# A change to a kernel

A Trainium2 kernel in Tile. Each change is traced through the code before it is run; then its result is given, and at the end why.

## The inputs

From the reference program:

~~~python
kernel_name = 'mk_recurrent_d1_jaxref_r4_19e06c'
def setup_inputs(seed: int=0):
    np.random.seed(seed)
    _w = jnp.asarray
    def _L0_attn_setup():
        import jax, jax.numpy as jnp
        import numpy as np
        EMBED_DIM = 256
        NUM_HEADS = 16
        CONTEXT = 250
        MAX_PERIOD = 10000.0
        HEAD_DIM = EMBED_DIM // NUM_HEADS
        def _apply_rope(q, k):
            B, H, T, D = q.shape
            ds = jnp.arange(D // 2, dtype=jnp.float32)
            freqs = jnp.exp(ds * (-np.log(MAX_PERIOD) * 2.0 / D))
            ts = jnp.arange(T, dtype=jnp.float32)
            ang = ts[:, None] * freqs[None, :]
            cos = jnp.cos(ang)
            sin = jnp.sin(ang)
            def rot(x):
                xr = x.reshape(B, H, T, D // 2, 2)
                xa, xb = (xr[..., 0], xr[..., 1])
                ya = xa * cos - xb * sin
                yb = xa * sin + xb * cos
                return jnp.stack([ya, yb], axis=-1).reshape(B, H, T, D)
            return (rot(q), rot(k))
        key = jax.random.key(seed)
        k1, k2, k3 = jax.random.split(key, 3)
        B, T = (2, 512)
        query = jax.random.normal(k1, (B, T, EMBED_DIM), jnp.float32)
        in_proj_w = jax.random.normal(k2, (3 * EMBED_DIM, EMBED_DIM), jnp.float32) * EMBED_DIM ** (-0.5)
        out_proj_w = jax.random.normal(k3, (EMBED_DIM, EMBED_DIM), jnp.float32) * EMBED_DIM ** (-0.5)
        return {'query': query, 'in_proj_w': in_proj_w, 'out_proj_w': out_proj_w}
    _L0_attn_in = _L0_attn_setup()
    def _L0_ffn_setup():
        import jax, jax.numpy as jnp
        import numpy as np
        import math
        D_IN = 256
        FEATURES = (1024, 1024, 256)
        BATCH, SEQ = (8, 512)
        def _conn_dense(kernel_bool, x):
            w = jnp.where(kernel_bool, jnp.float32(1.0), jnp.float32(-1.0))
            return x @ w
        key = jax.random.key(seed)
        kx, kk0, kk1, kk2 = jax.random.split(key, 4)
        x = jax.random.normal(kx, (BATCH, SEQ, D_IN), dtype=jnp.float32)
        k0 = jax.random.randint(kk0, (2 * D_IN, FEATURES[0]), 0, 2).astype(jnp.bool_)
        k1 = jax.random.randint(kk1, (FEATURES[0], FEATURES[1]), 0, 2).astype(jnp.bool_)
        k2 = jax.random.randint(kk2, (FEATURES[1], FEATURES[2]), 0, 2).astype(jnp.bool_)
        s0 = jnp.asarray(1.0 / math.sqrt(2 * D_IN), dtype=jnp.float32)
        s1 = jnp.asarray(1.0 / math.sqrt(FEATURES[0]), dtype=jnp.float32)
        s2 = jnp.asarray(1.0 / math.sqrt(FEATURES[1]), dtype=jnp.float32)
        return {'x': x, 'k0': k0, 'k1': k1, 'k2': k2, 's0': s0, 's1': s1, 's2': s2}
    _L0_ffn_in = _L0_ffn_setup()
    _d = {'L0_attn_query': _L0_attn_in['query'], 'L0_attn_in_proj_w': _L0_attn_in['in_proj_w'], 'L0_attn_out_proj_w': _L0_attn_in['out_proj_w'], 'L0_ffn_k0': _L0_ffn_in['k0'], 'L0_ffn_k1': _L0_ffn_in['k1'], 'L0_ffn_k2': _L0_ffn_in['k2'], 'L0_ffn_s0': _L0_ffn_in['s0'], 'L0_ffn_s1': _L0_ffn_in['s1'], 'L0_ffn_s2': _L0_ffn_in['s2']}
    _x0 = _d['L0_attn_query']
    _d['L0_attn_query'] = jax.random.normal(jax.random.fold_in(jax.random.key(seed), 1), (8, 512, 256), dtype=_x0.dtype)
    del _x0
    return _d
~~~

## The kernel

This version passes the check below.

~~~python
import heapq
import itertools
from contextlib import ExitStack
import concourse.bass as bass
import concourse.tile as tile
from concourse import mybir
from concourse.bass import ds, ts
from concourse.masks import make_identity
from concourse._compat import with_exitstack
F32 = mybir.dt.float32
F32R = mybir.dt.float32r
F16 = mybir.dt.float16
U8 = mybir.dt.uint8
AF = mybir.ActivationFunctionType
ALU = mybir.AluOpType
HEADS = 16
CONTEXT = 250
MAX_PERIOD = 10000.0
EPS = 1e-5
MASKED = -1e30
LEAST, MOST = 1e-20, 1e30
LEAST_VAR = 1e-11
X_SCALE, W1_SCALE = 2.0 ** 7, 2.0 ** -10
@with_exitstack
def tile_attention_times_gated_ffn(
    ctx: ExitStack,
    tc: tile.TileContext,
    x: bass.AP,
    w_qkv: bass.AP,
    w_o: bass.AP,
    k0: bass.AP,
    k1: bass.AP,
    k2: bass.AP,
    s: bass.AP,
    rope: bass.AP,
    out: bass.AP,
):
    nc = tc.nc
    P = 128
    B, T, E = x.shape
    H = HEADS
    D = E // H
    NT = T // P
    EC = E // P
    F0, F1 = k0.shape[1], k1.shape[1]
    NF0, NF1 = F0 // P, F1 // P
    SEEN = (CONTEXT + P) // 2 * 2
    WIN = 3 * P
    NG = H // 4
    assert CONTEXT <= 2 * P and D == 16 and EC == 2 and NT == 4 and NG == 4
    const = ctx.enter_context(tc.tile_pool(name="const", bufs=1))
    xpool = ctx.enter_context(tc.tile_pool(name="xpool", bufs=1))
    one = ctx.enter_context(tc.tile_pool(name="one", bufs=1))
    stacks = ctx.enter_context(tc.tile_pool(name="stacks", bufs=2))
    turned = ctx.enter_context(tc.tile_pool(name="turned", bufs=1))
    work = ctx.enter_context(tc.tile_pool(name="work", bufs=2))
    small = ctx.enter_context(tc.tile_pool(name="small", bufs=4))
    hpool = ctx.enter_context(tc.tile_pool(name="hpool", bufs=1))
    probs = ctx.enter_context(tc.tile_pool(name="probs", bufs=2))
    dram = ctx.enter_context(tc.tile_pool(name="dram", bufs=2, space=bass.MemoryType.DRAM))
    PSUM = bass.MemoryType.PSUM
    ps_s = ctx.enter_context(tc.tile_pool(name="ps_s", bufs=2, space=PSUM))
    ps_o = ctx.enter_context(tc.tile_pool(name="ps_o", bufs=1, space=PSUM))
    ps_m = ctx.enter_context(tc.tile_pool(name="ps_m", bufs=3, space=PSUM))
    xs = {}
    def load_x(b, t):
        xs[b, t] = xpool.tile([P, E], F32, tag=f"x{t}", name=f"x_{b}_{t}")
        queue = nc.scalar if b == 0 and t >= NT // 2 else nc.sync
        queue.dma_start(xs[b, t], x[b, ts(t, P), :])
    raw = ctx.enter_context(ExitStack())
    raw_pool = raw.enter_context(tc.tile_pool(name="raw", bufs=1))
    s_sb = const.tile([P, 5], F32, name="s_sb")
    first_half, second_half = s_sb[:, 3:4], s_sb[:, 4:5]
    wqkv_sb = const.tile([P, EC, 3 * E], F32, name="wqkv_sb")
    wo_sb = const.tile([P, EC, E], F32, name="wo_sb")
    rope_sb = const.tile([P, 2, T], F32, name="rope_sb")
    kb0 = raw_pool.tile([P, 2 * EC, F0], U8, name="kb0")
    kb1 = raw_pool.tile([P, NF0, F1], U8, name="kb1")
    kb2 = raw_pool.tile([P, NF1, E], U8, name="kb2")
    for t in range(NT):
        load_x(0, t)
    nc.scalar.dma_start(s_sb, s)
    nc.scalar.dma_start(wqkv_sb, w_qkv.rearrange("(c p) f -> p c f", p=P))
    nc.sync.dma_start(kb0, k0.rearrange("(c p) f -> p c f", p=P))
    nc.sync.dma_start(rope_sb, rope.rearrange("i p t -> p i t"))
    nc.scalar.dma_start(kb1, k1.rearrange("(c p) f -> p c f", p=P))
    nc.sync.dma_start(kb2, k2.rearrange("(c p) f -> p c f", p=P))
    nc.sync.dma_start(wo_sb, w_o.rearrange("(c p) f -> p c f", p=P))
    ident = const.tile([P, P], F32, name="ident")
    make_identity(nc, ident)
    ones = const.tile([P, NT], F32, name="ones")
    nc.gpsimd.memset(ones, 1.0)
    minus_half = const.tile([P, NT], F32, name="minus_half")
    nc.gpsimd.memset(minus_half, -0.5)
    v_pad = const.tile([P, NT, H // 2, 3, D], F32, name="v_pad")
    nc.gpsimd.memset(v_pad, 1.0)
    counts = const.tile([P, 3 * B], F32, name="counts")
    w0, w1, w2 = (
        {
            p: const.tile(shape, dt, name=f"w{i}{p}_sb")
            for p, dt in (("h", F16), ("l", F32R))
        }
        for i, shape in enumerate(([P, EC, F0], [P, NF0, F1], [P, NF1, E]))
    )
    sgn = const.tile([P, 3], F32, name="sgn")
    sgnx = const.tile([P, 1], F32, name="sgnx")
    sgn2 = const.tile([P, 3], F32, name="sgn2")
    sgnn = const.tile([P, 3], F32, name="sgnn")
    scales = const.tile([P, 2], F32, name="scales")
    def signs():
        nc.vector.tensor_scalar(sgn2, s_sb[:, 0:3], 0.0, None, ALU.is_gt)
        nc.vector.tensor_scalar(sgnn, s_sb[:, 0:3], 0.0, None, ALU.is_lt)
        nc.vector.tensor_tensor(sgn, sgn2, sgnn, ALU.subtract)
        nc.vector.tensor_scalar(sgnx, sgn[:, 0:1], X_SCALE, None, ALU.mult)
        nc.vector.tensor_scalar(sgn2, sgn, 2.0 * W1_SCALE, None, ALU.mult)
        nc.vector.tensor_scalar(sgnn, sgn, -W1_SCALE, None, ALU.mult)
    def make_w0(c):
        nc.vector.tensor_tensor(w0["h"][:, c], kb0[:, c], kb0[:, EC + c], ALU.subtract)
        nc.scalar.copy(w0["l"][:, c], w0["h"][:, c])
    def make_w1(f, p, engine):
        w, k = w1[p][:, :, ts(f, P)], kb1[:, :, ts(f, P)]
        if engine is nc.scalar:
            nc.scalar.activation(w, k, AF.Identity, bias=sgnn[:, 1:2], scale=sgn2[:, 1:2])
        else:
            engine.tensor_scalar(w, k, sgn2[:, 1:2], sgnn[:, 1:2], ALU.mult, ALU.add)
    def make_w2():
        for p in "hl":
            nc.gpsimd.tensor_scalar(w2[p], kb2, 2.0, -1.0, ALU.mult, ALU.add)
        mag = small.tile([P, 3], F32, tag="mag", name="mag")
        nc.vector.tensor_tensor(mag, s_sb[:, 0:3], sgn, ALU.mult)
        nc.vector.tensor_scalar(
            mag[:, 0:1], mag[:, 0:1], 8.0 / (X_SCALE * W1_SCALE), mag[:, 1:2],
            ALU.mult, ALU.mult,
        )
        nc.vector.tensor_tensor(scales[:, 0:1], mag[:, 0:1], s_sb[:, 2:3], ALU.mult)
        nc.vector.tensor_scalar(scales[:, 1:2], scales[:, 0:1], -1.0, None, ALU.mult)
    SEQ = 42.0
    L1, L2, L3 = 0.87, 3.45, 1.87
    states = {}
    def warm():
        pw = ps_m.tile([P, P], F32, tag="mm", name="warm")
        for n in range(16):
            nc.tensor.matmul(pw, ident, ident, start=(n == 0), stop=(n == 15))
    def run(pieces):
        clock, count_, due = 0.0, itertools.count(), []
        def follow(at, more):
            for delay, f in more if isinstance(more, list) else ():
                heapq.heappush(due, (at + delay, next(count_), f))
        for _, cost, f in sorted(pieces, key=lambda piece: piece[0]):
            while due and due[0][0] <= clock:
                at, _, g = heapq.heappop(due)
                follow(at, g())
            more = f()
            clock += cost
            follow(clock, more)
        while due:
            at, _, g = heapq.heappop(due)
            follow(at, g())
    def stats(b):
        st = states[b] = {}
        mv = small.tile([P, NT, 2], F32, tag="mv", name=f"mv_{b}")
        rstd = small.tile([P, NT], F32, tag="rstd", name=f"rstd_{b}")
        for t in range(NT):
            bn = small.tile([P, 6], F32, tag="bn", name=f"bn_{b}_{t}")
            nc.vector.bn_stats(bn, xs[b, t])
            nc.vector.bn_aggr(mv[:, t, :], bn)
        nc.vector.tensor_scalar(rstd, mv[:, :, 1], EPS, None, ALU.add)
        nc.gpsimd.tensor_tensor(rstd, rstd, minus_half, ALU.pow)
        nc.vector.scalar_tensor_tensor(
            mv[:, :, 1], mv[:, :, 1], LEAST_VAR, ones, ALU.is_ge, ALU.mult,
            accum_out=counts[:, 2 * B + b : 2 * B + b + 1],
        )
        st["mv"], st["rstd"] = mv, rstd
    def norm(b, t):
        st = states[b]
        xn = st["xn", t] = work.tile([P, E], F32, tag="xn", name=f"xn_{b}_{t}")
        nc.vector.tensor_scalar(
            xn, xs[b, t], st["mv"][:, t, 0:1], st["rstd"][:, t : t + 1],
            ALU.subtract, ALU.mult,
        )
    def turn_x(b, t, plain=False):
        st = states[b]
        xn = st.pop(("xn", t))
        if t == 0:
            st["xT"] = one.tile([P, EC, T], F32, tag="xT", name=f"xT_{b}")
            if plain:
                st["xp"] = one.tile([P, EC, T], F32, tag="xl", name=f"xp_{b}")
            else:
                for p, dt in (("h", F16), ("l", F32R)):
                    st["x" + p] = one.tile([P, EC, T], dt, tag="x" + p, name=f"x{p}_{b}")
        pt = ps_m.tile([P, EC, P], F32, tag="mm", name=f"xnT_ps_{b}_{t}")
        for c in range(EC):
            nc.tensor.transpose(pt[:, c, :], xn[:, ts(c, P)], ident)
        if plain:
            nc.vector.tensor_copy(st["xT"][:, :, ts(t, P)], pt)
            nc.scalar.mul(st["xp"][:, :, ts(t, P)], pt, sgnx)
            return
        hi, lo = (st["x" + p][:, :, ts(t, P)] for p in "hl")
        def parts_():
            xT = st["xT"][:, :, ts(t, P)]
            if b == 0:
                nc.scalar.copy(xT, pt)
            else:
                nc.vector.tensor_copy(xT, pt)
            nc.scalar.mul(hi, pt, sgnx)
        def low():
            nc.vector.scalar_tensor_tensor(lo, pt, sgnx, hi, ALU.mult, ALU.subtract)
        return [(0.0, parts_), (0.5, low)]
    def project_v(b, t):
        st = states[b]
        v = ps_m.tile([P, H // 2, 2, D], F32, tag="mm", name=f"v_ps_{b}_{t}")
        for c in range(EC):
            nc.tensor.matmul(
                v.rearrange("p n s d -> p (n s d)"),
                st["xT"][:, c, ts(t, P)],
                wqkv_sb[:, c, 2 * E :],
                start=(c == 0),
                stop=(c == EC - 1),
            )
        return [(0.0, lambda: nc.scalar.copy(v_pad[:, t, :, 0:3:2, :], v))]
    def project(b, what, part):
        st = states[b]
        col = E * "qk".index(what) + P * "ab".index(part)
        ps = ps_m.tile([P, T], F32, tag="mm", name=f"{what}{part}_ps_{b}")
        for c in range(EC):
            nc.tensor.matmul(
                ps, wqkv_sb[:, c, ds(col, P)], st["xT"][:, c, :],
                start=(c == 0), stop=(c == EC - 1),
            )
        m = turned.tile(
            [P, 2, T], F32, tag=f"m{part}", name=f"m_{what}{part}_{b}",
            bufs=2 if part == "a" else 1,
        )
        st[what, part] = m
        def times(i):
            nc.vector.tensor_tensor(
                m[:, i], ps, rope_sb[:, i if part == "a" else 1 - i], ALU.mult
            )
        def both():
            times(0)
            times(1)
            if part == "b":
                return [
                    (1.4, lambda: rotate(b, what)),
                    (4.0 if b else 7.0, lambda: split_hi(b, what)),
                    (5.1 if b else 8.2, lambda: split_lo(b, what)),
                ]
        return [(0.0, both)]
    def rotate(b, what):
        st = states[b]
        m, n = st[what, "a"], st.pop((what, "b"))
        for i, op in enumerate((ALU.subtract, ALU.add)):
            nc.gpsimd.tensor_tensor(m[:, i], m[:, i], n[:, i], op)
    def to_dram(b, what, part, tile_):
        st = states[b]
        for turn in range(2 if what == "q" else 1):
            if part == 0:
                st["dram", what, turn] = dram.tile(
                    [P, 4, T], F32, tag=f"{what}{turn}", name=f"d{what}{turn}_{b}"
                )
            nc.sync.dma_start(
                st["dram", what, turn][:, ds(2 * (part ^ turn), 2), :], tile_.bitcast(F32)
            )
    def split_hi(b, what):
        st = states[b]
        hi = st["hi"] = turned.tile([P, 2, T], F32R, tag="hi", name=f"{what}h_{b}")
        nc.scalar.copy(hi, st[what, "a"])
        to_dram(b, what, 0, hi)
    def split_lo(b, what):
        st = states[b]
        m = st.pop((what, "a"))
        lo = m.bitcast(F32R)
        nc.vector.tensor_tensor(lo, m, st["hi"].bitcast(F32), ALU.subtract)
        to_dram(b, what, 1, lo)
    def stack(b, g):
        st = states[b]
        for what in ("k0", "q0", "q1"):
            t = stacks.tile([P, T], F32R, tag=what, name=f"{what}_{b}_{g}")
            rows = st["dram", what[0], int(what[1])][32 * g : 32 * g + 32]
            nc.sync.dma_start(t.bitcast(F32), rows.rearrange("p n t -> (p n) t"))
            st[what, g] = t
    def prepare(b, plain=False):
        if b == 0:
            at = dict(stats=-40, norm=-38, x=-36, k=0, q=3, v=9.2)
            dx, dp, dv = 1.0, 1.5, 1.5
        else:
            at = dict(stats=9 if b > 1 else 12, norm=12.9, x=15, k=22, q=25, v=SEQ + 0.6)
            dx, dp, dv = 1.7, 1.5, 1.0
            at = {n: SEQ * (b - 1) + f for n, f in at.items()}
        out = [(at["stats"], 0, lambda: stats(b))]
        for t in range(NT):
            out += [
                (at["norm"] + dx * t, 0, lambda t=t: norm(b, t)),
                (at["x"] + dx * t, 0.25, lambda t=t: turn_x(b, t, plain)),
                (at["v"] + dv * t, 0.87, lambda t=t: project_v(b, t)),
            ]
        for what in "kq":
            out += [
                (at[what], 1.75, lambda w=what: project(b, w, "a")),
                (at[what] + dp, 1.75, lambda w=what: project(b, w, "b")),
            ]
        return out
    def layer(b, name, src, w, f, part=0, parts_=1, cols=slice(0, T)):
        st = states[b]
        nc_in = w["l"].shape[1]
        if f == 0 and part == 0 and cols.start == 0:
            for p, dt in (("h", F16), ("l", F32R)):
                st[name + p] = hpool.tile(
                    [P, NF0, T], dt, tag=f"{name}{p}", name=f"{name}{p}_{b}"
                )
        if part == 0:
            st["h"] = ps_m.tile([P, T], F32, tag="mm", name=f"h_ps_{b}_{f}")
        ph = st["h"][:, cols]
        of_both = [(p, c) for p in "hl" for c in range(nc_in)]
        n = len(of_both)
        for k in range(n * part // parts_, n * (part + 1) // parts_):
            p, c = of_both[k]
            nc.tensor.matmul(
                ph, w[p][:, c, ts(f, P)], st[src + p][:, c, cols],
                start=(k == 0), stop=(k == n - 1),
            )
        if part + 1 < parts_:
            return
        hi, lo = (st[name + p][:, f, cols] for p in "hl")
        def low():
            nc.vector.scalar_tensor_tensor(lo, ph, 0.0, hi, ALU.max, ALU.subtract)
        high = lambda: nc.scalar.activation(hi, ph, AF.Relu)
        return [(0.0, high), (0.6 if f + 1 < NF0 else 0.0, low)]
    def last(b, t, how):
        st = states[b]
        pz = ps_m.tile([P, E], F32, tag="mm", name=f"z_ps_{b}_{t}")
        if how == "at once":
            for c in range(NF1):
                nc.tensor.matmul(
                    pz, st["h2p"][:, c, ts(t, P)], w2["l"][:, c].bitcast(F32),
                    start=(c == 0), stop=(c == NF1 - 1),
                )
        else:
            for p in "hl":
                for c in range(NF1):
                    nc.tensor.matmul(
                        pz, st["h2" + p][:, c, ts(t, P)], w2[p][:, c],
                        start=(c == 0 and p == "h"), stop=(c == NF1 - 1 and p == "l"),
                    )
        gate = st["gate", t] = outs.tile([P, E], F32, tag=f"gate{t}", name=f"gate_{b}_{t}")
        if how == "final":
            den = denominator(b, t)
            def ends():
                nc.scalar.activation(den, pz, AF.Exp, scale=scales[:, 1:2])
                nc.vector.scalar_tensor_tensor(
                    gate, pz, scales[:, 0:1], st["att", t], ALU.mult, ALU.mult
                )
                return [(0.5, add)]
            def add():
                nc.scalar.activation(den, den, AF.Identity, bias=1.0)
                return [(0.4, final)]
            def final():
                nc.vector.reciprocal(den, den)
                nc.vector.tensor_tensor(gate, gate, den, ALU.mult)
                nc.vector.tensor_tensor(gate, gate, st["xr", t], ALU.add)
                nc.sync.dma_start(out[b, ts(t, P), :], gate)
            return [(0.0, ends)]
        def scale():
            nc.vector.tensor_scalar(gate, pz, scales[:, 0:1], None, ALU.mult)
            if how != "later":
                return [(0.5, lambda: gate_ready(b, t))]
        return [(0.0, scale)]
    def plain_ffn(b):
        st = states[b]
        for name, src, w in (("h1p", "xp", w0["l"]), ("h2p", "h1p", w1["l"])):
            h = st[name] = hpool.tile(
                [P, NF0, T], F32, tag=name[:2] + "l", name=f"{name}_{b}"
            )
            n = w.shape[1]
            for f in range(NF0):
                ps = ps_m.tile([P, T], F32, tag="mm", name=f"f_h_{b}_{f}")
                for c in range(n):
                    nc.tensor.matmul(
                        ps, w[:, c, ts(f, P)].bitcast(F32), st[src][:, c, :],
                        start=(c == 0), stop=(c == n - 1),
                    )
                nc.scalar.activation(h[:, f], ps, AF.Relu)
    def denominator(b, t):
        return work.tile([P, E], F32, tag="den", name=f"den_{b}_{t}")
    def gate_ready(b, t):
        st = states[b]
        gate, den = st["gate", t], denominator(b, t)
        nc.scalar.activation(den, gate, AF.Exp, scale=-1.0)
        def add():
            nc.gpsimd.tensor_scalar(den, den, 1.0, None, ALU.add)
            return [(0.9, invert_)]
        def invert_():
            nc.vector.reciprocal(den, den)
            return [(1.8, lambda: nc.gpsimd.tensor_tensor(gate, gate, den, ALU.mult))]
        return [(0.5, add)]
    HALF = NF1 * L2 / 2 + 2 * L3
    def last_at(b, t):
        if b + 1 < B:
            return SEQ * (b + 1) + 2 * L1 * (t + 1) + L3 * t
        half = t // 2
        return SEQ * b + NF0 * L1 + NT * L3 + HALF * (half + 1) - 2 * L3 + L3 * (t % 2)
    def late(b, t):
        if b + 1 == B:
            return SEQ * b + 40.0 + 0.9 * t
        return SEQ * (b + 1) + (31.0 + 3.5 * t if b + 2 < B else 18.0 + 2.5 * t)
    def finish_ffn(b, t, how):
        out = [(last_at(b, t), L3, lambda: last(b, t, how))]
        if how == "later":
            out.append((late(b, t) - 4.0, 0, lambda: gate_ready(b, t)))
        return out
    def ffn(b):
        now = SEQ * b + (NT * L3 if b == 0 else 0)
        out = []
        for f in range(NF0):
            out.append((now, L1, lambda f=f: layer(b, "h1", "x", w0, f)))
            now += L1
            if f % 2 and b > 0:
                now += L3
        if b + 1 == B:
            for half in range(2):
                cols = ts(half, T // 2)
                for f in range(NF1):
                    out.append((
                        now, L2 / 2,
                        lambda f=f, cols=cols: layer(b, "h2", "h1", w1, f, cols=cols),
                    ))
                    now += L2 / 2
                now += 2 * L3
            return out
        for f in range(NF1):
            for i in range(2):
                out.append(
                    (now, L2 / 2, lambda f=f, i=i: layer(b, "h2", "h1", w1, f, i, 2))
                )
                now += L2 / 2
        return out
    seen = [min(SEEN, T - j * P) for j in range(NT)]
    assert seen == [378, 378, 256, 128]
    cut = T - seen[0]
    whole_0, whole_1, whole_2, whole_3 = ((j, 0, n) for j, n in enumerate(seen))
    left_1, right_1 = (1, 0, cut), (1, cut, seen[1] - cut)
    steps = [
        [(0, *whole_0), (0, *left_1)],
        [(0, *right_1), (0, *whole_2)],
        [(0, *whole_3), (1, *whole_0)],
        [(1, *whole_1), (1, *whole_3)],
        [(1, *whole_2), (2, *whole_2)],
        [(2, *whole_0), (2, *left_1)],
        [(2, *right_1), (2, *whole_3), (3, *whole_3)],
        [(3, *whole_0), (3, *left_1)],
        [(3, *right_1), (3, *whole_2)],
    ]
    used = [[n for n, step_ in enumerate(steps) if g in {x[0] for x in step_}] for g in range(NG)]
    pending = []
    def once(f):
        calls = [f]
        return lambda: calls.pop()() if calls else None
    def scores(b, i):
        st = states[b]
        sc = [
            ps_s.tile([P, 2, T], F32, tag="sc", name=f"sc_{b}_{i}_{half}")
            for half in range(2)
        ]
        off = 0
        for g, j, first, n in steps[i]:
            for turn in range(2):
                for r in range(4):
                    row = slice(32 * r, 32 * r + 32)
                    nc.tensor.matmul(
                        sc[r // 2][:, r % 2, ds(off, n)],
                        st["k0", g][row, ts(j, P)],
                        st[f"q{turn}", g][row, ds(j * P + first, n)],
                        start=(turn == 0),
                        stop=(turn == 1),
                        skip_group_check=True,
                    )
            off += n
        return sc, off
    def exponentials(b, i, sc, n):
        p = probs.tile([P, 4, T], F32, tag="p", name=f"p_{b}_{i}")
        def exps():
            for half in range(2):
                nc.scalar.activation(
                    p[:, 2 * half : 2 * half + 2, :n], sc[half][:, :, :n], AF.Exp,
                    scale=D ** -0.5,
                )
            return [(1.8, masks)]
        masks = once(lambda: mask(i, p))
        return p, masks, once(exps)
    def mask(i, p):
        off = 0
        for g, j, first, n in steps[i]:
            if first == 0:
                block = p[:, :, ds(off, P)]
                nc.gpsimd.affine_select(
                    out=block, in_=block, compare_op=ALU.is_ge, fill=0.0,
                    base=0, pattern=[[0, 4], [1, P]], channel_multiplier=-1,
                )
            beyond = first + n - CONTEXT
            if beyond > 0:
                block = p[:, :, ds(off + n - beyond, beyond)]
                nc.gpsimd.affine_select(
                    out=block, in_=block, compare_op=ALU.is_ge,
                    fill=0.0, base=-1, pattern=[[0, 4], [-1, beyond]],
                    channel_multiplier=1,
                )
            off += n
    def v_columns(j, g, r):
        of_pair = v_pad[:, j, 4 * (g // 2) + r].rearrange("p three d -> p (three d)")
        return of_pair[:, ds(D * (g % 2), 2 * D)]
    over = []
    def values(b, i, p):
        st = states[b]
        blocks, off = [], 0
        for g, j, first, n in steps[i]:
            blocks.append((g, j, first, n, p, off))
            off += n
        g = over[0][0] if over else blocks[0][0]
        assert over or i == 0 or st["group"] == g or blocks[0][1:3] == (0, 0)
        now = [x for x in over + blocks if x[0] == g]
        now.sort(key=lambda x: x[1:3] != (0, 0))
        over[:] = [x for x in blocks if x[0] != g]
        if now[0][1:3] == (0, 0):
            st["po"] = ps_o.tile([P, T], F32, tag="po", name=f"po_{b}_{g}")
            st["group"] = g
        po = st["po"]
        done = i >= used[g][-1]
        for k, (_, j, first, n, p_, off) in enumerate(now):
            for r in range(4):
                nc.tensor.matmul(
                    po[32 * r : 32 * r + 32, ds(j * P + first, n)],
                    v_columns(j, g, r),
                    p_[:, r, ds(off, n)],
                    start=(j == 0),
                    stop=(done and k == len(now) - 1),
                    skip_group_check=True,
                )
        if done:
            return [(0.0, lambda: keep(b, g, po))]
    def keep(b, g, po):
        st = states[b]
        if g % 2 == 0:
            for name, rows in (("V", first_half), ("S", second_half)):
                tile_ = st["half", name] = outs.tile(
                    [P, T], F32, tag=f"{name}{g // 2}", name=f"{name}_{b}_{g}",
                    bufs=2 if name == "V" else 1,
                )
                nc.scalar.mul(tile_, po, rows)
        else:
            for name, rows in (("V", second_half), ("S", first_half)):
                tile_ = st[name, g // 2] = st.pop(("half", name))
                nc.vector.scalar_tensor_tensor(tile_, po, rows, tile_, ALU.mult, ALU.add)
    def flush():
        if pending:
            *before, of_step = pending.pop()
            for f in before:
                f()
            return values(*of_step)
    def step(b, i):
        sc, n = scores(b, i)
        had = len(pending)
        more = flush() or []
        p, masks, exps = exponentials(b, i, sc, n)
        pending.append((exps, masks, (b, i, p)))
        return [(-0.7 if had else 0.0, exps)] + more
    def attention(b, among):
        first, end = SEQ * b + (18.6 if b == 0 else 0.0), ends_at(b)
        inside = sorted((at, cost) for at, cost, _ in among if first <= at < end)
        whole = sum(cost for _, cost in inside)
        times, done = [], 0.0
        for at, cost in inside:
            if len(times) < len(steps) and done * len(steps) >= whole * len(times):
                times.append(at - 0.01)
            done += cost
        out = []
        for n in range(len(steps)):
            out.append((times[n], 1.7, lambda n=n: step(b, n)))
        for g in range(NG):
            at = times[used[g - 2][-1]] + 0.01 if g > 1 else first - (10.0 if b else 2.0)
            if b and g == 1:
                at = first + 0.01
            out.append((at, 0, lambda g=g: stack(b, g)))
        if b + 1 == B:
            out.append((end, 0.7, flush))
        return out
    def ends_at(b):
        return SEQ * b + (30.0 if b + 1 == B else SEQ)
    def invert(b, pair, n):
        part = states[b]["S", pair][:, ts(n, T // 4)]
        nc.vector.reciprocal(part, part)
    def divide(b, pair):
        st = states[b]
        V, S = st["V", pair], st["S", pair]
        R = turned.tile([P, 2, T], F32, tag="hi", name=f"R_{b}_{pair}")[:, 0]
        nc.vector.stream_shuffle(R, S, [(n + D) % 32 for n in range(32)])
        def product():
            nc.gpsimd.tensor_tensor(V, V, R, ALU.mult)
            nc.gpsimd.tensor_scalar(R, S, 1 / MOST, None, ALU.is_ge)
            return [(8.0 if b + 1 < B else 1.5, count)]
        def count():
            n = 2 * b + pair
            nc.vector.scalar_tensor_tensor(
                R, S, 1 / LEAST, R, ALU.is_le, ALU.mult, accum_out=counts[:, n : n + 1]
            )
        return [(2.0, product)]
    def project_o(b, t, final=False):
        st = states[b]
        pp = ps_m.tile([P, E], F32, tag="mm", name=f"att_ps_{b}_{t}")
        for c in range(EC):
            nc.tensor.matmul(
                pp, st["V", c][:, ts(t, P)], wo_sb[:, c, :],
                start=(c == 0), stop=(c == EC - 1),
            )
        xr = work.tile([P, E], F32, tag="xr", name=f"xr_{b}_{t}")
        nc.sync.dma_start(xr, x[b, ts(t, P), :])
        st["xr", t] = xr
        if final:
            att = st["att", t] = work.tile([P, E], F32, tag="xn", name=f"att_{b}_{t}")
            return [(0.0, lambda: nc.scalar.copy(att, pp))]
        def product():
            y = st["gate", t]
            nc.vector.tensor_tensor(y, pp, y, ALU.mult)
            return [(0.5, store)]
        def store():
            y = st.pop(("gate", t))
            nc.gpsimd.tensor_tensor(y, y, xr, ALU.add)
            nc.sync.dma_start(out[b, ts(t, P), :], y)
        return [(0.0, product)]
    def finish(b, final=False):
        out = []
        for t in range(NT):
            end = final and t >= NT // 2
            out.append((late(b, t), 0.87, lambda t=t, end=end: project_o(b, t, end)))
        return out
    def divisions(b):
        out = []
        for pair in range(2):
            if b + 1 < B:
                first, d = (SEQ * b + 29.0, 2.0) if pair == 0 else (SEQ * (b + 1) + 4.2, 2.0)
            else:
                first, d = SEQ * b + (20.0 if pair == 0 else 30.6), 1.3
            for n in range(4):
                out.append((first + d * n, 0, lambda p=pair, n=n: invert(b, p, n)))
            out.append((first + d * 4, 0, lambda p=pair: divide(b, p)))
        return out
    whole = small.tile([1, 1], mybir.dt.int32, tag="whole", name="whole")
    def add_up():
        total = ps_m.tile([1, 3 * B], F32, tag="mm", name="total")
        nc.tensor.matmul(total, ones[:, 0:1], counts, start=True, stop=True)
        found_f = small.tile([1, 1], F32, tag="found", name="found_f")
        nc.vector.tensor_reduce(found_f, total, mybir.AxisListType.X, ALU.add)
        nc.vector.tensor_copy(whole, found_f)
    outs = None
    def swap():
        nonlocal outs
        raw.close()
        outs = ctx.enter_context(tc.tile_pool(name="outs", bufs=1))
    everything = [
        (-38.5, 0, signs), (-40.5, 0, warm),
        (18.2, 0, make_w2), (22.5, 0, swap), (SEQ * (B - 1) + 45.0, 0, add_up),
    ]
    for c in range(EC):
        everything.append((-30 + 0.1 * c, 0, lambda c=c: make_w0(c)))
    for w, f, at, engine in (
        ("l", 0, -20, nc.gpsimd), ("l", 1, -19, nc.gpsimd), ("l", 2, -18, nc.gpsimd),
        ("h", 0, -17, nc.scalar), ("h", 1, -16, nc.scalar), ("h", 2, 5, nc.gpsimd),
        ("l", 3, 9.0, nc.gpsimd), ("l", 4, 9.1, nc.gpsimd), ("l", 5, 9.2, nc.gpsimd),
        ("l", 6, 9.3, nc.gpsimd), ("l", 7, 9.4, nc.gpsimd), ("h", 3, 15.2, nc.scalar),
        ("h", 4, 17.0, nc.scalar), ("h", 5, 18.7, nc.scalar), ("h", 6, 20.4, nc.scalar),
        ("h", 7, 22.2, nc.scalar),
    ):
        everything.append((at, 0, lambda f=f, w=w, e=engine: make_w1(f, w, e)))
    for b in range(B):
        everything += prepare(b) + ffn(b)
        for t in range(NT):
            how = "later" if b + 1 < B else "soon" if t < NT // 2 else "final"
            everything += finish_ffn(b, t, how)
            if b + 1 < B:
                at = SEQ * b + 1.5 if b else 2.0
                everything.append((at + t, 0, lambda b=b, t=t: load_x(b + 1, t)))
        everything += divisions(b) + finish(b, b + 1 == B)
    for b in range(B):
        everything += attention(b, everything)
    ET = mybir.EngineType
    with tc.manual_schedule(engines={ET.PE, ET.DVE, ET.Activation, ET.Pool, ET.SP}):
        run(everything)
    n_rows = P * 2 * B * T + B * T
    found = nc.values_load(whole[0:1, 0:1], min_val=0, max_val=n_rows)
    def shifted(b, g, t, r, po):
        st = states[b]
        row = slice(32 * r, 32 * r + 32)
        j0 = max(0, t - 2)
        n = (t + 1 - j0) * P
        h = 4 * g + r
        sc = ps_s.tile([P, 2, T], F32, tag="sc", name=f"f_sc_{b}_{t}_{h}")
        for turn in range(2):
            nc.tensor.matmul(
                sc[:, 0, :n],
                st[f"q{turn}", g][row, ts(t, P)],
                st["k0", g][row, ds(j0 * P, n)],
                start=(turn == 0),
                stop=(turn == 1),
            )
        p = probs.tile([P, 4, WIN], F32, tag="p", name=f"f_p_{b}_{t}_{h}")
        x_, e, eT = p[:, 0, :n], p[:, 1, :n], p[:, 2, :]
        nc.scalar.copy(x_, sc[:, 0, :n])
        off = (t - j0) * P
        nc.gpsimd.affine_select(
            out=x_, in_=x_, compare_op=ALU.is_ge, fill=MASKED,
            base=off, pattern=[[-1, n]], channel_multiplier=1,
        )
        nc.gpsimd.affine_select(
            out=x_, in_=x_, compare_op=ALU.is_ge, fill=MASKED,
            base=CONTEXT - 1 - off, pattern=[[1, n]], channel_multiplier=-1,
        )
        top = small.tile([P, 1], F32, tag="top", name=f"f_top_{b}_{t}_{h}")
        nc.vector.tensor_reduce(top, x_, mybir.AxisListType.X, ALU.max)
        nc.vector.tensor_scalar(x_, x_, top, None, ALU.subtract)
        nc.scalar.activation(e, x_, AF.Exp, scale=D ** -0.5)
        pt = ps_s.tile([P, 2, T], F32, tag="sc", name=f"f_pt_{b}_{t}_{h}")
        for j in range(n // P):
            nc.tensor.transpose(pt[:, 0, ts(j, P)], e[:, ts(j, P)], ident)
        nc.scalar.copy(eT[:, :n], pt[:, 0, :n])
        for j in range(n // P):
            nc.tensor.matmul(
                po[32 * r : 32 * r + 32, ts(t, P)],
                v_columns(j0 + j, g, r),
                eT[:, ts(j, P)],
                start=(j == 0),
                stop=(j == n // P - 1),
            )
    with tc.If(found < n_rows):
        for b in range(B):
            for t in range(NT):
                load_x(b, t)
            run(prepare(b, plain=True))
            plain_ffn(b)
            for t in range(NT):
                run(finish_ffn(b, t, "at once"))
            for g in range(NG):
                stack(b, g)
                po = ps_o.tile([P, T], F32, tag="po", name=f"f_po_{b}_{g}")
                for t in range(NT):
                    for r in range(4):
                        shifted(b, g, t, r, po)
                keep(b, g, po)
            run(divisions(b))
            run(finish(b))
def _rope(t, d):
    import numpy as np
    i = np.arange(d // 2, dtype=np.float32)
    freqs = np.exp(i * np.float32(-np.log(MAX_PERIOD) * 2.0 / d)).astype(np.float32)
    ang = np.arange(t, dtype=np.float32)[:, None] * freqs[None, :]
    both = np.stack([np.cos(ang).T, np.sin(ang).T])
    return np.tile(both, (1, HEADS, 1)).astype(np.float32)
def kernel(**inputs):
    import numpy as np
    import concourse.bacc as bacc
    from concourse.bass_utils import run_bass_kernel_spmd
    given = {k: np.asarray(v) for k, v in inputs.items()}
    x = given["L0_attn_query"]
    B, T, E = x.shape
    D = E // HEADS
    pairs = np.arange(E).reshape(HEADS, D // 2, 2).transpose(2, 0, 1).reshape(-1)
    by_place = np.arange(E).reshape(2, 2, 4, D).transpose(0, 2, 1, 3).reshape(-1)
    order = np.concatenate([pairs, E + pairs, 2 * E + by_place])
    scales = [given[f"L0_ffn_s{i}"].reshape(()) for i in range(3)]
    s = np.tile(np.array(scales + [0, 0], np.float32), (128, 1))
    s[:, 3] = np.arange(128) % 32 < D
    s[:, 4] = 1 - s[:, 3]
    laid_out = {
        "x": x,
        "w_qkv": given["L0_attn_in_proj_w"][order].T,
        "w_o": given["L0_attn_out_proj_w"].T[by_place],
        "k0": given["L0_ffn_k0"],
        "k1": given["L0_ffn_k1"],
        "k2": given["L0_ffn_k2"],
        "s": s,
        "rope": _rope(T, D),
    }
    nc = bacc.Bacc(
        "TRN2", target_bir_lowering=False, num_devices=1, dynamic_dma_scratch_size=1024
    )
    arrays, args = {}, []
    for name, a in laid_out.items():
        a = np.ascontiguousarray(a)
        arrays[f"in_{name}_dram"] = a
        args.append(
            nc.dram_tensor(
                f"in_{name}_dram", a.shape, mybir.dt.from_np(a.dtype), kind="ExternalInput"
            ).ap()
        )
    args.append(nc.dram_tensor("out_dram", (B, T, E), F32, kind="ExternalOutput").ap())
    with tile.TileContext(nc) as tc:
        tile_attention_times_gated_ffn(tc, *args)
    r = run_bass_kernel_spmd(nc, [arrays], core_ids=[0])
    return r.results[0]["out_dram"]
~~~

## The check

Each version is built for the chip and then run in the instruction-level simulator with its race detector on. The run must end, and the outputs must be finite and agree with the reference within bounds. A version can fail by a data race, a semaphore race, a deadlock, NaN or inf, wrong values, a read of memory that it has not written, or a refusal by the build. The simulator fills memory that was never written with NaN and refuses most reads of bytes that still belong to an earlier tile. Tile gives a tile its slot at its first write; tiles of one tag take their slots in the order in which the code first writes them, while other ready work may be reordered; a deadlock over slots is found when the kernel is built.

## Change 1, to the kernel above

~~~diff
--- before.py
+++ after.py
@@ -284,7 +284,7 @@
             at = dict(stats=-40, norm=-38, x=-36, k=0, q=3, v=9.2)
             dx, dp, dv = 1.0, 1.5, 1.5
         else:
-            at = dict(stats=9 if b > 1 else 12, norm=12.9, x=15, k=22, q=25, v=SEQ + 0.6)
+            at = dict(stats=9 if b > 1 else 12, norm=14.9, x=17, k=22, q=25, v=SEQ + 0.6)
             dx, dp, dv = 1.7, 1.5, 1.0
             at = {n: SEQ * (b - 1) + f for n, f in at.items()}
         out = [(at["stats"], 0, lambda: stats(b))]
@@ -479,14 +479,16 @@
     def exponentials(b, i, sc, n):
         p = probs.tile([P, 4, T], F32, tag="p", name=f"p_{b}_{i}")
         def exps():
-            for half in range(2):
-                nc.scalar.activation(
-                    p[:, 2 * half : 2 * half + 2, :n], sc[half][:, :, :n], AF.Exp,
-                    scale=D ** -0.5,
-                )
-            return [(1.8, masks)]
+            half_of(0)
+            return [(0.3, second)]
+        def half_of(half):
+            nc.scalar.activation(
+                p[:, 2 * half : 2 * half + 2, :n], sc[half][:, :, :n], AF.Exp,
+                scale=D ** -0.5,
+            )
+        second = once(lambda: half_of(1) or [(1.2, masks)])
         masks = once(lambda: mask(i, p))
-        return p, masks, once(exps)
+        return p, lambda: (second(), masks()), once(exps)
     def mask(i, p):
         off = 0
         for g, j, first, n in steps[i]:
@@ -564,7 +566,7 @@
         pending.append((exps, masks, (b, i, p)))
         return [(-0.7 if had else 0.0, exps)] + more
     def attention(b, among):
-        first, end = SEQ * b + (18.6 if b == 0 else 0.0), ends_at(b)
+        first, end = SEQ * b + (20.6 if b == 0 else 0.0), ends_at(b)
         inside = sorted((at, cost) for at, cost, _ in among if first <= at < end)
         whole = sum(cost for _, cost in inside)
         times, done = [], 0.0
@@ -595,8 +597,10 @@
         nc.vector.stream_shuffle(R, S, [(n + D) % 32 for n in range(32)])
         def product():
             nc.gpsimd.tensor_tensor(V, V, R, ALU.mult)
+            return [(3.0 if b + 1 < B else 0.0, below)]
+        def below():
             nc.gpsimd.tensor_scalar(R, S, 1 / MOST, None, ALU.is_ge)
-            return [(8.0 if b + 1 < B else 1.5, count)]
+            return [(4.0 if b + 1 < B else 1.5, count)]
         def count():
             n = 2 * b + pair
             nc.vector.scalar_tensor_tensor(
~~~

### Trace

1. The diff by hunk.
 - `prepare`: for b ≥ 1, `norm` moves 12.9 → 14.9 and `x` moves 15 → 17. `k=22`, `q=25` and `dx = 1.7` stay. Touched: tags `xn`, `xT`, `xh`, `xl`, and the `mm` banks.
 - `exponentials`: the second half's Exp becomes its own deferred call `second`, 0.3 later, with the masks 1.2 after that. Touched: the `sc` PSUM tiles and tag `p`.
 - `attention`: for b = 0, `first` moves 18.6 → 20.6, which moves the early step times and the first two `stack` calls.
 - `divide`: the is_ge on R leaves `product` for `below`, so the delays become 2.0 + 3.0 + 4.0. Touched: R on tag `hi`, and S.

2. How order is fixed. `run` iterates over `sorted(pieces, key=lambda piece: piece[0])`. The key decides the order in which pieces are called, and `clock` decides only when deferred calls pop. The loop sits under `tc.manual_schedule` for all five engines. Dependencies are drawn from the order in which the code writes the instructions, so a read traced before its producer gets no wait on it.

3. `xn` slots under hunk 1, b = 1. `norm` keys are 14.9, 16.6, 18.3, 20.0. `turn_x` keys are 17.0, 18.7, 20.4, 22.1. Tag `xn` has two slots. The third `norm` (18.3) comes after the first turn (17.0), and the fourth (20.0) after the second turn (18.7). At most two tiles are alive, so this place closes on those keys.

4. Are `xT`, `xh` and `xl` of the earlier batch still wanted when the new tiles are first written?
 - For b = 1, the last layer-one piece of batch 0 has key 7.48 + 7·0.87 = 13.57, below 17. `project_v(0, 3)` has key 9.2 + 4.5 = 13.7, also below 17.
 - For b = 2, `project_v(1, 3)` has key 42 + 0.6 + 3 = 45.6 and the new `xT` starts at 59. Layer one of batch 1 ends at 42 + 8·0.87 + 4·1.87 = 56.44.
 - The old readers precede the new writers.

5. Are the four turns of the new `xT` done before the projections read it? Keys for b = 1:
 - `turn_x(1, t)`: 17.0 + 1.7t = 17.0, 18.7, 20.4, 22.1.
 - `project(1, "k", "a")`: 22.0. `project(1, "k", "b")`: 23.5.
 
 The old last turn was 15 + 5.1 = 20.1, below 22. Now 22.1 > 22.0, so sorting puts `project(1, "k", "a")` ahead of `turn_x(1, 3)`.

6. What that projection reads. Its matmul takes `st["xT"][:, c, :]`, all 512 columns, for c = 0 and 1. `turn_x` writes only `st["xT"][:, :, ts(t, P)]`, in `parts_`. The tile `xT_1` was made at t = 0, and its columns 0:384 are written by turns 0 to 2. Columns 384:512 get their only write from `parts_` of turn 3, which is traced after the matmul. Could a deferred call supply it earlier? No: `parts_` is returned by `turn_x(1, 3)` itself, which has not been called.

7. What those bytes hold. `xT` lives in pool `one` with `bufs=1`, so `xT_1` takes the slot of `xT_0`. In columns 384:512 the slot still holds batch 0's transposed rows, bytes of an earlier tile. The later copy of turn 3 becomes a write after the matmul's read. It waits for the matmul, and nothing makes the matmul wait for it. No cycle arises: PE runs the projection and then the transposes, and the copy follows both. The fault therefore shows as a read of another tile's data.

8. A middle and the last batch. For b = 4, 42·3 + 17 + 5.1 = 148.1 against 42·3 + 22 = 148.0. For b = 7, 252 + 22.1 against 252 + 22.0. The inversion repeats in all seven later batches. A rounding error cannot close a gap of 0.1. Batch 0 is untouched: its turns are at −36 to −33 and `k=0`.

9. Hunk 2: can `second` be lost, or run after the next step claims `sc`?
 - Tag `sc` has two slots, both taken per step, and `scores` runs before `flush`. So the next `scores` gets its slots only once both Exps are done.
 - With `had` true, `exps` is due at clock − 0.7 and `second` at clock − 0.4. The `while due` loop pops both before any next piece.
 - Only the very first step has `had` = 0, which puts `second` at clock + 0.3. `times[1]` requires one ninth of the batch's remaining cost, about 2, to pass first, and each half layer costs 1.725. `second` therefore pops in between.
 - `half_of(1) or [...]` gives the list, since `half_of` returns None. At a flush, `exps` and then `(second(), masks())` cover every case, and `once` stops repeats.

10. Hunk 3. `stack(0, 0)` and `stack(0, 1)` now have key 18.6, later than before, so the DRAM writes of `split_lo` have more room. `swap` at 22.5 creates `outs`. Its first user is `keep` for group 0, traced at step 3's flush because `used[0]` ends at step 2, and `times[3]` lies well beyond 22.5.

11. Hunk 4. R is shuffled, multiplied into V, overwritten by `below`, and then read by `count`. The order of calls is unchanged and the total delay is 9 instead of 10. Pair 1 of batch b starts its divide at 42(b+1) + 12.2 and ends near 21.2. The next `split_hi` on tag `hi` follows the k projection of key 23.5, so `hi` is not claimed while R is still to be used.

12. Weighing. Hunks 2 to 4 close. Hunk 1 puts the k projection of every batch from 1 on ahead of the write of its last 128 columns, on every schedule, since the trace order is fixed. Wrong values would follow if the read were let through, but the simulator's refusal of bytes of an earlier tile comes first. The forecast is a refused read of `xT_1` columns 384:512 by `project(1, "k", "a")`.

Verdict before the run: it reads memory that it has not written, or goes out of bounds (chance of passing: 3 in 100).

### Result

The version read memory that it had not written, or went out of bounds.

~~~text
RuntimeError: Attempt to read data for sbuf tensor xT_1_402 (id: 69) accessed memory that's potentially conflicting with
  - xT_0_188 (line 185, id: 42)
~~~

## Trying a fix

Step 5 found this fault and step 7 its bytes: the message's `xT_1_402` is the tile that `project(1, "k", "a")` reads too early, and `xT_0_188` is the earlier tile in that slot. The repair tried here puts the projection's key above 22.1 in every later batch.

~~~diff
--- before.py
+++ after.py
@@ -285,5 +285,5 @@
             dx, dp, dv = 1.0, 1.5, 1.5
         else:
-            at = dict(stats=9 if b > 1 else 12, norm=14.9, x=17, k=22, q=25, v=SEQ + 0.6)
+            at = dict(stats=9 if b > 1 else 12, norm=14.9, x=17, k=22.2, q=25, v=SEQ + 0.6)
             dx, dp, dv = 1.7, 1.5, 1.0
             at = {n: SEQ * (b - 1) + f for n, f in at.items()}
~~~

With `k=22.2` the last turn, 22.1, precedes the k projections, 22.2 and 23.7, and its `parts_` pops before the next piece, so all 512 columns are written. The new keys stay below `q=25`. Batch 0's second step moves from 22.09 to 23.055. The `mm` tiles only swap the turn and the projection, still with three slots. The remaining risk is a fault that the refused read hid; passing is likely. Chance of passing: 87 in 100.

The patched version passed the check.

The pass confirms that the last turn's copy now precedes both k projections; the patched version was not run on a chip. The patch cures the fault and keeps `norm=14.9` and `x=17`; of the keys in `prepare`, only the two k keys of each later batch move, by 0.2. Hunks 2 to 4 were run only together. The forecast's "to 23.055" is false: the zero-cost `swap` at 22.5 also counts in `inside`, so the second step gets 22.49.

## Why change 1 failed

The case is decided by code: `run` calls pieces in the order of `sorted(pieces, key=lambda piece: piece[0])`, and Tile tracks dependencies in that order. Before the change the last turn stood at 15 + 5.1 = 20.1, ahead of 22.

A chip would be harmed too (not run): the late copy only waits for the read, so by the code k's first part would use batch 0's last 128 columns, and likewise in later batches.

The trace in hindsight. The forecast was right, and steps 5 and 6 decided it.

One number is false. Step 9 says one ninth of the remaining cost is "about 2". Inside 20.6 to 42 lie twelve half layers (20.7), one turn (0.25) and four projections (7.0), 27.95 in all, so a ninth is about 3.1. Its conclusion, that `second` pops in between, stands.

Step 1's "2.0 + 3.0 + 4.0" and step 11's "9 instead of 10" hold only for `b + 1 < B`; the last batch keeps 2.0 + 1.5 = 3.5. The step also compares deferred delays, which run on `clock`, with keys. The patched version keeps hunks 2 to 4 of the change, and its pass settles those doubts for the simulator only.

To carry over. When a change shifts the start key or the spacing of a series of producers in a list run in sorted order, or the key of a consumer, compute the last producer's key (start plus spacing times one less than the count) and compare it with the key of the first consumer that reads what that producer writes.
